# Dense-feature column of the layer-1 operand: its source buffer and its place in the Vector engine's spread step

A Trainium2 kernel in raw Bass, reviewed for correctness before it was run.

## The reference

~~~python
import numpy as np
import jax
import jax.numpy as jnp
def _softmax(x, axis=-1):
    return jax.nn.softmax(x, axis=axis)
def _gelu(x):
    return jax.nn.gelu(x, approximate=True)
def _silu(x):
    return jax.nn.silu(x)
def _sigmoid(x):
    return jax.nn.sigmoid(x)
def _layernorm(x, axis=-1, eps=1e-05):
    m = jnp.mean(x, axis=axis, keepdims=True)
    v = jnp.var(x, axis=axis, keepdims=True)
    return (x - m) / jnp.sqrt(v + eps)
def _scatter_add(tgt, idx, src, axis=0):
    return tgt.at[idx].add(src)
def _segment_sum(src, seg, n):
    return jax.ops.segment_sum(src, seg, n)
kernel_name = 'mk_dlrm_tower_d1_rec_r8_e173c3'
def setup_inputs(seed: int=0):
    np.random.seed(seed)
    _w = jnp.asarray
    def _rec_inputs():
        import jax
        import jax.numpy as jnp
        _tk = jax.random.key(seed)
        ids = jnp.stack([jax.random.randint(jax.random.fold_in(_tk, 200 + f), (512,), 0, v, jnp.int32) for f, v in enumerate([1250, 1250, 1250, 1250, 12500, 1250, 125000, 12500, 1250, 12500, 1250, 12500, 1000, 12500, 1000, 1250, 1250, 1250, 1000, 1000, 1250, 1250, 1000, 1250, 1250, 12500])], axis=1)
        tbl_0 = 0.05 * jax.random.normal(jax.random.fold_in(_tk, 500 + 0), (1250, 128), jnp.float32)
        tbl_1 = 0.05 * jax.random.normal(jax.random.fold_in(_tk, 500 + 1), (1250, 128), jnp.float32)
        tbl_2 = 0.05 * jax.random.normal(jax.random.fold_in(_tk, 500 + 2), (1250, 128), jnp.float32)
        tbl_3 = 0.05 * jax.random.normal(jax.random.fold_in(_tk, 500 + 3), (1250, 128), jnp.float32)
        tbl_4 = 0.05 * jax.random.normal(jax.random.fold_in(_tk, 500 + 4), (12500, 128), jnp.float32)
        tbl_5 = 0.05 * jax.random.normal(jax.random.fold_in(_tk, 500 + 5), (1250, 128), jnp.float32)
        tbl_6 = 0.05 * jax.random.normal(jax.random.fold_in(_tk, 500 + 6), (125000, 128), jnp.float32)
        tbl_7 = 0.05 * jax.random.normal(jax.random.fold_in(_tk, 500 + 7), (12500, 128), jnp.float32)
        tbl_8 = 0.05 * jax.random.normal(jax.random.fold_in(_tk, 500 + 8), (1250, 128), jnp.float32)
        tbl_9 = 0.05 * jax.random.normal(jax.random.fold_in(_tk, 500 + 9), (12500, 128), jnp.float32)
        tbl_10 = 0.05 * jax.random.normal(jax.random.fold_in(_tk, 500 + 10), (1250, 128), jnp.float32)
        tbl_11 = 0.05 * jax.random.normal(jax.random.fold_in(_tk, 500 + 11), (12500, 128), jnp.float32)
        tbl_12 = 0.05 * jax.random.normal(jax.random.fold_in(_tk, 500 + 12), (1000, 128), jnp.float32)
        tbl_13 = 0.05 * jax.random.normal(jax.random.fold_in(_tk, 500 + 13), (12500, 128), jnp.float32)
        tbl_14 = 0.05 * jax.random.normal(jax.random.fold_in(_tk, 500 + 14), (1000, 128), jnp.float32)
        tbl_15 = 0.05 * jax.random.normal(jax.random.fold_in(_tk, 500 + 15), (1250, 128), jnp.float32)
        tbl_16 = 0.05 * jax.random.normal(jax.random.fold_in(_tk, 500 + 16), (1250, 128), jnp.float32)
        tbl_17 = 0.05 * jax.random.normal(jax.random.fold_in(_tk, 500 + 17), (1250, 128), jnp.float32)
        tbl_18 = 0.05 * jax.random.normal(jax.random.fold_in(_tk, 500 + 18), (1000, 128), jnp.float32)
        tbl_19 = 0.05 * jax.random.normal(jax.random.fold_in(_tk, 500 + 19), (1000, 128), jnp.float32)
        tbl_20 = 0.05 * jax.random.normal(jax.random.fold_in(_tk, 500 + 20), (1250, 128), jnp.float32)
        tbl_21 = 0.05 * jax.random.normal(jax.random.fold_in(_tk, 500 + 21), (1250, 128), jnp.float32)
        tbl_22 = 0.05 * jax.random.normal(jax.random.fold_in(_tk, 500 + 22), (1000, 128), jnp.float32)
        tbl_23 = 0.05 * jax.random.normal(jax.random.fold_in(_tk, 500 + 23), (1250, 128), jnp.float32)
        tbl_24 = 0.05 * jax.random.normal(jax.random.fold_in(_tk, 500 + 24), (1250, 128), jnp.float32)
        tbl_25 = 0.05 * jax.random.normal(jax.random.fold_in(_tk, 500 + 25), (12500, 128), jnp.float32)
        _rk = jax.random.fold_in(_tk, 7)
        r_dense_features = -0.000520686 + 1.00062 * jax.random.normal(jax.random.fold_in(_rk, 101), (512, 128), jnp.float32)
        W_top1 = 0.0405887 * jax.random.normal(jax.random.fold_in(_tk, 801), (607, 512), jnp.float32)
        W_top2 = 0.0441942 * jax.random.normal(jax.random.fold_in(_tk, 802), (512, 256), jnp.float32)
        W_top3 = 0.0625 * jax.random.normal(jax.random.fold_in(_tk, 803), (256, 1), jnp.float32)
        b_top1 = jnp.zeros((512,), jnp.float32)
        b_top2 = jnp.zeros((256,), jnp.float32)
        return (r_dense_features, ids, tbl_0, tbl_1, tbl_2, tbl_3, tbl_4, tbl_5, tbl_6, tbl_7, tbl_8, tbl_9, tbl_10, tbl_11, tbl_12, tbl_13, tbl_14, tbl_15, tbl_16, tbl_17, tbl_18, tbl_19, tbl_20, tbl_21, tbl_22, tbl_23, tbl_24, tbl_25, W_top1, b_top1, W_top2, b_top2, W_top3)
    r_dense_features, ids, tbl_0, tbl_1, tbl_2, tbl_3, tbl_4, tbl_5, tbl_6, tbl_7, tbl_8, tbl_9, tbl_10, tbl_11, tbl_12, tbl_13, tbl_14, tbl_15, tbl_16, tbl_17, tbl_18, tbl_19, tbl_20, tbl_21, tbl_22, tbl_23, tbl_24, tbl_25, W_top1, b_top1, W_top2, b_top2, W_top3 = _rec_inputs()
    def _L0_rec_setup():
        import jax, jax.numpy as jnp
        import numpy as np
        NUM_SPARSE = 26
        EMBED_DIM = 128
        BATCH = 2048
        key = jax.random.key(seed)
        k1, k2 = jax.random.split(key)
        dense_features = jax.random.normal(k1, (BATCH, EMBED_DIM), dtype=jnp.float32)
        sparse_features = jax.random.normal(k2, (BATCH, NUM_SPARSE, EMBED_DIM), dtype=jnp.float32)
        return {'dense_features': dense_features, 'sparse_features': sparse_features}
    _L0_rec_all = _L0_rec_setup()
    _L0_rec_in = {k: v for k, v in _L0_rec_all.items() if k in ()}
    del _L0_rec_all
    return {'r_dense_features': r_dense_features, 'ids': ids, 'tbl_0': tbl_0, 'tbl_1': tbl_1, 'tbl_2': tbl_2, 'tbl_3': tbl_3, 'tbl_4': tbl_4, 'tbl_5': tbl_5, 'tbl_6': tbl_6, 'tbl_7': tbl_7, 'tbl_8': tbl_8, 'tbl_9': tbl_9, 'tbl_10': tbl_10, 'tbl_11': tbl_11, 'tbl_12': tbl_12, 'tbl_13': tbl_13, 'tbl_14': tbl_14, 'tbl_15': tbl_15, 'tbl_16': tbl_16, 'tbl_17': tbl_17, 'tbl_18': tbl_18, 'tbl_19': tbl_19, 'tbl_20': tbl_20, 'tbl_21': tbl_21, 'tbl_22': tbl_22, 'tbl_23': tbl_23, 'tbl_24': tbl_24, 'tbl_25': tbl_25, 'W_top1': W_top1, 'b_top1': b_top1, 'W_top2': W_top2, 'b_top2': b_top2, 'W_top3': W_top3}
def reference(r_dense_features, ids, tbl_0, tbl_1, tbl_2, tbl_3, tbl_4, tbl_5, tbl_6, tbl_7, tbl_8, tbl_9, tbl_10, tbl_11, tbl_12, tbl_13, tbl_14, tbl_15, tbl_16, tbl_17, tbl_18, tbl_19, tbl_20, tbl_21, tbl_22, tbl_23, tbl_24, tbl_25, W_top1, b_top1, W_top2, b_top2, W_top3):
    import jax
    import jax.numpy as jnp
    def _L0_rec_ref(dense_features, sparse_features):
        import jax, jax.numpy as jnp
        import numpy as np
        NUM_SPARSE = 26
        EMBED_DIM = 128
        BATCH = 2048
        F = NUM_SPARSE + 1
        combined = jnp.concatenate([dense_features[:, None, :], sparse_features], axis=1)
        interactions = jnp.einsum('bfd,bgd->bfg', combined, combined)
        iu, ju = jnp.triu_indices(F, k=1)
        interactions_flat = interactions[:, iu, ju]
        return jnp.concatenate([dense_features, interactions_flat], axis=1)
    e = jnp.stack([tbl_0[ids[:, 0]], tbl_1[ids[:, 1]], tbl_2[ids[:, 2]], tbl_3[ids[:, 3]], tbl_4[ids[:, 4]], tbl_5[ids[:, 5]], tbl_6[ids[:, 6]], tbl_7[ids[:, 7]], tbl_8[ids[:, 8]], tbl_9[ids[:, 9]], tbl_10[ids[:, 10]], tbl_11[ids[:, 11]], tbl_12[ids[:, 12]], tbl_13[ids[:, 13]], tbl_14[ids[:, 14]], tbl_15[ids[:, 15]], tbl_16[ids[:, 16]], tbl_17[ids[:, 17]], tbl_18[ids[:, 18]], tbl_19[ids[:, 19]], tbl_20[ids[:, 20]], tbl_21[ids[:, 21]], tbl_22[ids[:, 22]], tbl_23[ids[:, 23]], tbl_24[ids[:, 24]], tbl_25[ids[:, 25]]], axis=1)
    z = _L0_rec_ref(r_dense_features, e)
    z = z.reshape(z.shape[0], -1)
    h = jnp.concatenate([z, r_dense_features], axis=1)
    h = jnp.maximum(h @ W_top1 + b_top1, 0.0)
    h = jnp.maximum(h @ W_top2 + b_top2, 0.0)
    y = h @ W_top3
    return y
_drawn_inputs = setup_inputs
def setup_inputs(seed=0):
    import zlib
    import numpy as np
    out = dict(_drawn_inputs(seed))
    spreads = {'b_top1': (0.0, 0.1), 'b_top2': (0.0, 0.1)}
    factors = {}
    for name, (base, spread) in spreads.items():
        noise = np.random.default_rng([zlib.crc32(name.encode()), seed]).standard_normal(out[name].shape)
        drawn = base * np.exp(spread * noise) if base else spread * noise
        out[name] = jnp.asarray(drawn.astype(out[name].dtype))
    for name, factor in factors.items():
        out[name] = (out[name] * factor).astype(out[name].dtype)
    return out
~~~

## The kernel before

This version passed the check below.

~~~python
from contextlib import ExitStack
import concourse.bass as bass
from concourse import mybir
F32 = mybir.dt.float32
BF16 = mybir.dt.bfloat16
I32 = mybir.dt.int32
I16 = mybir.dt.int16
ALU = mybir.AluOpType
ACT = mybir.ActivationFunctionType
P = 128
BATCH = 512
TABLES = 26
FEATURES = TABLES + 1
HOT = (12, 14, 18, 19)
HOT_ROWS = 1000
HP = 125
HC = HOT_ROWS // HP
NHOT = len(HOT)
COLD = tuple(f for f in range(TABLES) if f not in HOT)
EXTRAS = 1 + NHOT
GB = 64
GROUPS = BATCH // GB
PAIRS = GROUPS // 2
PB = 2 * GB
GATHERS = len(COLD) // 2
BANKFULS = (4, 4, 3)
NB = len(BANKFULS)
SLOT = 32
QUADRANTS = P // SLOT
COLS = 28
STEPS = COLS // QUADRANTS
KT = STEPS + 1
FOURS = GB // QUADRANTS
ALL_TILES = (0, STEPS)
CUTS = [0] + [(EXTRAS + 2 * sum(BANKFULS[:c + 1])) // QUADRANTS for c in range(NB - 1)] + [STEPS]
CUT_TILES = [(CUTS[c], CUTS[c + 1]) for c in range(NB)]
H1, H2 = 512, 256
N1 = H1 // P
def dlrm_program(nc, ids, first_row, hot_ids, row_number, hot_tables, table, dense_t, eye, w1, w1_again, w2, b2, w3, y):
    with ExitStack() as ctx:
        def sb(name, shape, dt=F32):
            return ctx.enter_context(nc.sbuf_tensor(name, shape, dt))
        def ps(name, shape):
            return ctx.enter_context(nc.psum_tensor(name, shape, F32))
        def sem(name):
            return ctx.enter_context(nc.semaphore(name))
        ids_sb = sb("ids_sb", [P, GROUPS * GATHERS], I32)
        first_sb = sb("first_sb", [P, GATHERS])
        index = [sb(f"index{s}", [P, GATHERS], I32) for s in range(2)]
        rows = [sb(f"rows{s}", [P, GATHERS, P]) for s in range(2)]
        hot_ids_sb = sb("hot_ids_sb", [HP, NHOT * BATCH], I32)
        hot_ids_16 = sb("hot_ids_16", [HP, NHOT * BATCH], I16)
        row_number_sb = sb("row_number_sb", [HP, HC])
        hot_sb = sb("hot_sb", [HP, NHOT, HC, P])
        hot_rest = sb("hot_rest", [HP, NHOT, HC, P])
        hot_part = [sb(f"hot_part{i}", [HP, NHOT, HC, P], BF16) for i in range(3)]
        onehot = sb("onehot", [HP, HC, NHOT * PB], BF16)
        dense_sb = sb("dense_sb", [P, BATCH])
        eye_sb = sb("eye_sb", [P, P])
        feats = [sb(f"feats{s}", [P, GB, COLS]) for s in range(2)]
        dots = sb("dots", [P, KT, PB])
        w1_sb = sb("w1_sb", [P, KT, H1])
        w1_again_sb = sb("w1_again_sb", [P, H1])
        w2_sb = sb("w2_sb", [P, N1, H2])
        b2_sb = sb("b2_sb", [1, H2])
        ones = sb("ones", [1, P])
        w3_sb = sb("w3_sb", [P, H2])
        h1_sb = sb("h1_sb", [P, H1])
        weighted = sb("weighted", [P, H2])
        y_sb = sb("y_sb", [P, PAIRS])
        turned = [ps(f"turned{i}", [P, 512]) for i in range(NB)]
        gram = [ps(f"gram{s}", [P, 512]) for s in range(2)]
        h1_ps = ps("h1_ps", [P, H1])
        h2_ps = ps("h2_ps", [P, 512])
        hot_ps = ps("hot_ps", [P, NHOT, PB])
        ids_in = sem("ids_in")
        hot_ids_in = [sem(f"hot_ids_in{i}") for i in range(2)]
        row_number_in = sem("row_number_in")
        hot_in = [sem(f"hot_in{k}") for k in range(NHOT)]
        eye_in = sem("eye_in")
        dense_in = sem("dense_in")
        w1_in = sem("w1_in")
        w2_in = sem("w2_in")
        constants_set = sem("constants_set")
        w1_merged = sem("w1_merged")
        index_ready = sem("index_ready")
        index_taken = sem("index_taken")
        rows_in = [[sem(f"rows_in{s}_{c}") for c in range(NB)] for s in range(2)]
        rows_used = sem("rows_used")
        hot_ids_ready = sem("hot_ids_ready")
        onehot_ready = sem("onehot_ready")
        rest_ready = sem("rest_ready")
        part_ready = [sem(f"part_ready{i}") for i in range(3)]
        hot_mm = sem("hot_mm")
        turned_out = [sem(f"turned_out{i}") for i in range(2)]
        extras_placed = sem("extras_placed")
        gram_ready = sem("gram_ready")
        spread_act = sem("spread_act")
        spread_dve = sem("spread_dve")
        h1_mm = sem("h1_mm")
        h1_ready = sem("h1_ready")
        h2_mm = sem("h2_mm")
        y_ready = sem("y_ready")
        y_out = sem("y_out")
        block = ctx.enter_context(nc.Block())
        @block.sync
        def _(sp):
            sp.dma_start(ids_sb[:, :], ids).then_inc(ids_in, 16)
            sp.dma_start(row_number_sb[:, :], row_number).then_inc(row_number_in, 16)
            one_pair = NHOT * PB
            sp.dma_start(hot_ids_sb[:, 0:one_pair], hot_ids[0:one_pair].partition_broadcast(HP)).then_inc(hot_ids_in[0], 16)
            for k in range(NHOT):
                sp.dma_start(hot_sb[:, k, :, :], hot_tables[k].rearrange("(p c) d -> p c d", c=HC)).then_inc(hot_in[k], 16)
            sp.dma_start(eye_sb[:, :], eye).then_inc(eye_in, 16)
            sp.dma_start(hot_ids_sb[:, one_pair:], hot_ids[one_pair:].partition_broadcast(HP)).then_inc(hot_ids_in[1], 16)
            sp.dma_start(dense_sb[:, :], dense_t).then_inc(dense_in, 16)
            sp.dma_start(w1_again_sb[:, :], w1_again).then_inc(w1_in, 16)
            for t in range(KT):
                sp.dma_start(w1_sb[:, t, :], w1[:, t, :]).then_inc(w1_in, 16)
            sp.dma_start(w2_sb[:, :, :], w2).then_inc(w2_in, 16)
            sp.dma_start(b2_sb[:, :], b2).then_inc(w2_in, 16)
            sp.dma_start(w3_sb[:, :], w3.partition_broadcast(P)).then_inc(w2_in, 16)
            sp.wait_ge(y_ready, PAIRS)
            sp.dma_start(y, y_sb[:, :]).then_inc(y_out, 16)
            sp.wait_ge(y_out, 16)
        @block.gpsimd
        def _(pool):
            def gather(pair, s, first):
                g = pair * 2 + s
                pool.wait_ge(index_ready, g + 1)
                k = 0
                for c, n in enumerate(BANKFULS):
                    if not first:
                        pool.wait_ge(rows_used, (g - 2) * NB + c + 1)
                        pool.sem_inc(index_taken, 1)
                    elif c == 0:
                        pool.sem_inc(index_taken, 1)
                    for _ in range(n):
                        nc.gpsimd.indirect_dma_start(
                            rows[s][:, k, :], None, table,
                            bass.IndirectOffsetOnAxis(ap=index[s][:, k:k + 1], axis=0),
                        ).then_inc(rows_in[s][c], 16)
                        k += 1
            for s in range(2):
                gather(0, s, True)
            with pool.Fori(1, PAIRS) as pair:
                for s in range(2):
                    gather(pair, s, False)
        def place_turned(eng, copy, pair, r):
            s, c = r // NB, r % NB
            n = 2 * BANKFULS[c]
            f0 = EXTRAS + 2 * sum(BANKFULS[:c])
            eng.wait_ge(rows_used, pair * (2 * NB) + r + 1)
            copy(feats[s][:, :, f0:f0 + n].rearrange("p b f -> p f b"),
                 turned[c][:, 0:n * GB].rearrange("p (f b) -> p f b", b=GB)).then_inc(turned_out[r % 2], 1)
        def spread(eng, copy, done, pair, s, quadrants, tiles=ALL_TILES, turn=1):
            eng.wait_ge(gram_ready, pair * 2 + s + turn)
            t0, t1 = tiles
            for j in quadrants:
                mine = gram[s][SLOT * j:SLOT * j + FEATURES, 0:FOURS * COLS].rearrange("p (m i q) -> p m i q", i=STEPS, q=QUADRANTS)
                rows_of = min(FEATURES, QUADRANTS * t1)
                for q in range(QUADRANTS):
                    last = copy(dots[SLOT * q:SLOT * q + rows_of, t0:t1, s * GB + j:(s + 1) * GB:QUADRANTS]
                                .rearrange("p i m -> p m i"), mine[0:rows_of, :, t0:t1, q])
            last.then_inc(done, 1)
        @block.vector
        def _(dve):
            def make_index(pair, s, first):
                g = pair * 2 + s
                if not first:
                    for c in range(NB):
                        dve.wait_ge(rows_in[s][c], pair * (16 * BANKFULS[c]))
                nc.vector.tensor_tensor(index[s][:, :], ids_sb[:, bass.ds(g * GATHERS, GATHERS)], first_sb[:, :],
                                        ALU.add).then_inc(index_ready, 1)
            def make_onehot(pair):
                dve.wait_ge(hot_ids_ready, 2 if not isinstance(pair, int) or pair else 1)
                for c in range(HC):
                    nc.vector.tensor_scalar(onehot[:, c, :], hot_ids_16[:, bass.ds(pair * (NHOT * PB), NHOT * PB)],
                                            row_number_sb[:, c:c + 1], None, ALU.is_equal).then_inc(onehot_ready, 1)
            def split_rest(k, i, whole):
                dve.wait_ge(part_ready[i], k + 1)
                out, signal = (hot_rest, rest_ready) if i == 0 else (hot_part[2], part_ready[2])
                nc.vector.tensor_tensor(out[:, k, :, :], whole[:, k, :, :], hot_part[i][:, k, :, :],
                                        ALU.subtract).then_inc(signal, 1)
            def place_extras(pair):
                for s in range(2):
                    nc.vector.tensor_copy(feats[s][:, :, 0], dense_sb[:, bass.ds(pair * PB + s * GB, GB)])
                dve.wait_ge(hot_mm, pair + 1)
                for s in range(2):
                    nc.vector.tensor_copy(feats[s][:, :, 1:EXTRAS].rearrange("p b k -> p k b"),
                                          hot_ps[:, :, s * GB:(s + 1) * GB]).then_inc(extras_placed, 1)
            def spread_group(pair, s, tiles=ALL_TILES, turn=1):
                if tiles[0] == 0:
                    dve.wait_ge(gram_ready, pair * 2 + s + 1)
                    nc.vector.tensor_copy(dots[:, STEPS, s * GB:(s + 1) * GB],
                                          dense_sb[:, bass.ds(pair * PB + s * GB, GB)])
                spread(dve, nc.vector.tensor_copy, spread_dve, pair, s, (2, 3), tiles, turn)
            def finish(pair):
                dve.wait_ge(h2_mm, pair + 1)
                nc.vector.scalar_tensor_tensor(out=weighted[:, :], in0=h2_ps[:, 0:H2], scalar=0.0, in1=w3_sb[:, :],
                                               op0=ALU.max, op1=ALU.mult,
                                               accum_out=y_sb[:, bass.ds(pair, 1)]).then_inc(y_ready, 1)
            dve.wait_ge(ids_in, 32)
            make_index(0, 0, True)
            make_index(0, 1, True)
            dve.wait_ge(row_number_in, 16)
            make_onehot(0)
            split_rest(0, 0, hot_sb)
            for k in range(1, NHOT):
                split_rest(k, 0, hot_sb)
                split_rest(k - 1, 1, hot_rest)
            split_rest(NHOT - 1, 1, hot_rest)
            for s in range(2):
                nc.vector.memset(feats[s][:, :, FEATURES], 0.0).then_inc(constants_set, 1)
            nc.vector.memset(dots[:, :, :], 1.0).then_inc(constants_set, 1)
            nc.vector.memset(ones[:, :], 1.0).then_inc(constants_set, 1)
            place_turned(dve, nc.vector.tensor_copy, 0, 0)
            dve.wait_ge(dense_in, 16)
            place_extras(0)
            make_index(1, 0, False)
            place_turned(dve, nc.vector.tensor_copy, 0, 2)
            make_onehot(1)
            dve.wait_ge(constants_set, 4)
            spread_group(0, 0)
            dve.wait_ge(w1_in, 16 * (KT + 1))
            nc.vector.tensor_tensor(w1_sb[:, STEPS, :], w1_sb[:, STEPS, :], w1_again_sb[:, :],
                                    ALU.add).then_inc(w1_merged, 1)
            place_turned(dve, nc.vector.tensor_copy, 0, 4)
            make_index(1, 1, False)
            spread_group(0, 1)
            dve.wait_ge(w2_in, 48)
            with dve.Fori(1, PAIRS - 1) as pair:
                place_extras(pair)
                place_turned(dve, nc.vector.tensor_copy, pair, 0)
                make_onehot(pair + 1)
                make_index(pair + 1, 0, False)
                place_turned(dve, nc.vector.tensor_copy, pair, 2)
                spread_group(pair, 0)
                place_turned(dve, nc.vector.tensor_copy, pair, 4)
                make_index(pair + 1, 1, False)
                finish(pair - 1)
                spread_group(pair, 1)
            last = PAIRS - 1
            place_extras(last)
            place_turned(dve, nc.vector.tensor_copy, last, 0)
            place_turned(dve, nc.vector.tensor_copy, last, 2)
            spread_group(last, 0)
            finish(last - 1)
            spread_group(last, 1, CUT_TILES[0])
            place_turned(dve, nc.vector.tensor_copy, last, 4)
            for c in range(1, NB):
                spread_group(last, 1, CUT_TILES[c], 1 + c)
            finish(last)
        @block.scalar
        def _(act):
            def split_part(k, i, whole):
                if i == 0:
                    act.wait_ge(hot_in[k], 16)
                else:
                    act.wait_ge(rest_ready, k + 1)
                nc.scalar.copy(hot_part[i][:, k, :, :], whole[:, k, :, :]).then_inc(part_ready[i], 1)
            def relu_h1(pair):
                act.wait_ge(h1_mm, pair + 1)
                nc.scalar.activation(h1_sb[:, :], h1_ps[:, :], ACT.Relu).then_inc(h1_ready, 1)
            def cast_ids(i, ids_of):
                act.wait_ge(hot_ids_in[i], 16)
                nc.scalar.copy(hot_ids_16[:, ids_of], hot_ids_sb[:, ids_of]).then_inc(hot_ids_ready, 1)
            act.dma_start(first_sb[:, :], first_row).then_inc(ids_in, 16)
            cast_ids(0, slice(0, NHOT * PB))
            split_part(0, 0, hot_sb)
            for k in range(1, NHOT):
                split_part(k, 0, hot_sb)
                split_part(k - 1, 1, hot_rest)
            split_part(NHOT - 1, 1, hot_rest)
            cast_ids(1, slice(NHOT * PB, NHOT * BATCH))
            place_turned(act, nc.scalar.copy, 0, 1)
            place_turned(act, nc.scalar.copy, 0, 3)
            act.wait_ge(constants_set, 4)
            spread(act, nc.scalar.copy, spread_act, 0, 0, (0, 1))
            place_turned(act, nc.scalar.copy, 0, 5)
            spread(act, nc.scalar.copy, spread_act, 0, 1, (0, 1))
            def turned_and_spread(pair, tail):
                place_turned(act, nc.scalar.copy, pair, 1)
                relu_h1(pair - 1)
                spread(act, nc.scalar.copy, spread_act, pair, 0, (0, 1))
                place_turned(act, nc.scalar.copy, pair, 3)
                if tail:
                    for c in range(NB - 1):
                        spread(act, nc.scalar.copy, spread_act, pair, 1, (0, 1), CUT_TILES[c], 1 + c)
                place_turned(act, nc.scalar.copy, pair, 5)
                spread(act, nc.scalar.copy, spread_act, pair, 1, (0, 1), *((CUT_TILES[-1], NB) if tail else ()))
            with act.Fori(1, PAIRS - 1) as pair:
                turned_and_spread(pair, False)
            turned_and_spread(PAIRS - 1, True)
            relu_h1(PAIRS - 1)
        @block.tensor
        def _(pe):
            def hot_lookup(pair, tables):
                if tables[0] == 0:
                    pe.wait_ge(onehot_ready, HC * (pair + 1))
                for k in tables:
                    for i in range(3):
                        pe.wait_ge(part_ready[i], k + 1)
                        for c in range(HC):
                            last = nc.tensor.matmul(hot_ps[:, k, :], hot_part[i][:, k, c, :],
                                                    onehot[:, c, k * PB:(k + 1) * PB],
                                                    start=i == 0 and c == 0, stop=i == 2 and c == HC - 1)
                if tables[-1] == NHOT - 1:
                    last.then_inc(hot_mm, 1)
            def turn(pair, r, first):
                s, c = r // NB, r % NB
                pe.wait_ge(rows_in[s][c], (pair + 1) * (16 * BANKFULS[c]))
                if r >= NB:
                    pe.wait_ge(turned_out[(r - NB) % 2], pair * NB + (r - NB) // 2 + 1)
                elif not first:
                    pe.wait_ge(turned_out[(r + NB) % 2], (pair - 1) * NB + (r + NB) // 2 + 1)
                for i in range(BANKFULS[c]):
                    last = nc.tensor.transpose(turned[c][:, i * P:(i + 1) * P],
                                               rows[s][:, sum(BANKFULS[:c]) + i, :], eye_sb[:, :])
                last.then_inc(rows_used, 1)
            def form_dots(pair, s, tiles=ALL_TILES):
                pe.wait_ge(extras_placed, pair * 2 + s + 1)
                r = s * NB + (NB - 1 if tiles == ALL_TILES else CUT_TILES.index(tiles))
                for i in range(2):
                    pe.wait_ge(turned_out[i], pair * NB + (r - i) // 2 + 1)
                if tiles != ALL_TILES and tiles[0] > 0:
                    pe.wait_ge(spread_dve, pair * 2 + 1 + CUT_TILES.index(tiles))
                    pe.wait_ge(spread_act, pair * 2 + 1 + CUT_TILES.index(tiles))
                v0, v1 = (QUADRANTS * t for t in tiles)
                u1 = min(FEATURES, v1)
                for m in range(FOURS):
                    for j in range(QUADRANTS):
                        b = QUADRANTS * m + j
                        last = nc.tensor.matmul(gram[s][SLOT * j:SLOT * j + u1, m * COLS + v0:m * COLS + v1],
                                                feats[s][:, b, 0:u1], feats[s][:, b, v0:v1], start=True, stop=True)
                last.then_inc(gram_ready, 1)
            def layer1(pair, tiles, spreads=0):
                if spreads:
                    pe.wait_ge(spread_dve, pair * 2 + spreads)
                    pe.wait_ge(spread_act, pair * 2 + spreads)
                for t in tiles:
                    for n in range(N1):
                        last = nc.tensor.matmul(h1_ps[:, n * PB:(n + 1) * PB], w1_sb[:, t, n * P:(n + 1) * P], dots[:, t, :],
                                                start=t == STEPS and n == 0, stop=t == STEPS - 1, skip_group_check=True)
                if tiles[-1] == STEPS - 1:
                    last.then_inc(h1_mm, 1)
            def bias2(pair):
                if isinstance(pair, int) and pair:
                    pe.wait_ge(y_ready, pair)
                nc.tensor.matmul(h2_ps[:, 0:H2], ones[:, :], b2_sb[:, :], start=True, stop=False)
            def layer2(pair, chunks):
                if chunks[0] == 0:
                    pe.wait_ge(h1_ready, pair + 1)
                for n in chunks:
                    last = nc.tensor.matmul(h2_ps[:, 0:H2], h1_sb[:, n * PB:(n + 1) * PB], w2_sb[:, n, :],
                                            start=False, stop=n == N1 - 1)
                if chunks[-1] == N1 - 1:
                    last.then_inc(h2_mm, 1)
            hot_lookup(0, range(NHOT))
            pe.wait_ge(eye_in, 16)
            for r in range(NB):
                turn(0, r, True)
            pe.wait_ge(constants_set, 4)
            form_dots(0, 0)
            hot_lookup(1, (0,))
            turn(0, 3, True)
            hot_lookup(1, (1,))
            turn(0, 4, True)
            hot_lookup(1, (2,))
            turn(0, 5, True)
            pe.wait_ge(w2_in, 48)
            form_dots(0, 1)
            pe.wait_ge(w1_merged, 1)
            def first_half(pair):
                hot_lookup(pair, (3,))
                turn(pair, 0, False)
                layer1(pair - 1, (STEPS, 0, 1, 2), spreads=2)
                turn(pair, 1, False)
                layer1(pair - 1, (3, 4, 5))
                turn(pair, 2, False)
                layer1(pair - 1, (6,))
                form_dots(pair, 0)
                turn(pair, 3, False)
                bias2(pair - 1)
            with pe.Fori(1, PAIRS - 1) as pair:
                first_half(pair)
                layer2(pair - 1, (0, 1))
                hot_lookup(pair + 1, (0,))
                turn(pair, 4, False)
                layer2(pair - 1, (2, 3))
                hot_lookup(pair + 1, (1,))
                turn(pair, 5, False)
                hot_lookup(pair + 1, (2,))
                form_dots(pair, 1)
            last = PAIRS - 1
            first_half(last)
            layer2(last - 1, range(N1))
            form_dots(last, 1, CUT_TILES[0])
            turn(last, 4, False)
            layer1(last, (STEPS,) + tuple(range(*CUT_TILES[0])), spreads=2)
            form_dots(last, 1, CUT_TILES[1])
            turn(last, 5, False)
            layer1(last, range(*CUT_TILES[1]), spreads=3)
            bias2(last)
            form_dots(last, 1, CUT_TILES[2])
            layer1(last, range(*CUT_TILES[2]), spreads=4)
            layer2(last, range(N1))
def kernel(**inputs):
    import numpy as np
    import concourse.bacc as bacc
    from concourse.bass_utils import run_bass_kernel_spmd
    a = {k: np.asarray(v) for k, v in inputs.items()}
    cold = [a[f"tbl_{f}"] for f in COLD]
    starts = np.cumsum([0] + [len(t) for t in cold[:-1]]).astype(np.float32)
    ids = a["ids"][:, COLD].reshape(GROUPS, GB, GATHERS, 2).transpose(3, 1, 0, 2).reshape(P, GROUPS * GATHERS)
    first_row = np.repeat(starts.reshape(GATHERS, 2).T, GB, axis=0)
    hot_ids = a["ids"][:, HOT].reshape(PAIRS, PB, NHOT).transpose(0, 2, 1).reshape(-1)
    row_number = np.arange(HOT_ROWS, dtype=np.float32).reshape(HP, HC)
    slot = {0: 0}
    slot.update({1 + f: n for n, f in enumerate(HOT + COLD, 1)})
    w = a["W_top1"]
    w1 = np.zeros((P, KT, H1), np.float32)
    pair_row = P
    for f in range(FEATURES):
        for g in range(f + 1, FEATURES):
            u, v = sorted((slot[f], slot[g]))
            w1[SLOT * (v % QUADRANTS) + u, v // QUADRANTS] = w[pair_row]
            pair_row += 1
    w1[FEATURES, 0] = a["b_top1"]
    w1[:, STEPS] = w[0:P]
    arrays = {
        "ids": ids, "first_row": first_row, "hot_ids": hot_ids, "row_number": row_number,
        "hot_tables": np.stack([a[f"tbl_{f}"] for f in HOT]), "table": np.concatenate(cold, axis=0),
        "dense_t": a["r_dense_features"].T, "eye": np.eye(P, dtype=np.float32),
        "w1": w1, "w1_again": w[pair_row:pair_row + P],
        "w2": a["W_top2"].reshape(N1, P, H2).transpose(1, 0, 2),
        "b2": a["b_top2"].reshape(1, H2), "w3": a["W_top3"].reshape(H2),
    }
    arrays = {k: np.ascontiguousarray(v) for k, v in arrays.items()}
    nc = bacc.Bacc("TRN2", target_bir_lowering=False, num_devices=1)
    args = [nc.dram_tensor(k, v.shape, mybir.dt.from_np(v.dtype), kind="ExternalInput").ap() for k, v in arrays.items()]
    y = nc.dram_tensor("y", (P, PAIRS), F32, kind="ExternalOutput").ap()
    dlrm_program(nc, *args, y)
    result = run_bass_kernel_spmd(nc, [arrays], core_ids=[0])
    return result.results[0]["y"].T.reshape(BATCH, 1)
~~~

## The change

The last tile of `dots` holds the dense features that layer 1 multiplies by the merged dense weights. The change fills it from column 0 of `feats[s]`, where the dense features of the same group already sit for the dot products, and no longer from `dense_sb`. The copy moves into `spread`, behind the wait on `gram_ready` that is already there, so `spread_group` no longer needs its own wait. Only the Vector engine makes the copy, and only on the call that covers the first tiles.

~~~diff
--- before.py
+++ after.py
@@ -154,8 +154,11 @@
             copy(feats[s][:, :, f0:f0 + n].rearrange("p b f -> p f b"),
                  turned[c][:, 0:n * GB].rearrange("p (f b) -> p f b", b=GB)).then_inc(turned_out[r % 2], 1)
         def spread(eng, copy, done, pair, s, quadrants, tiles=ALL_TILES, turn=1):
             eng.wait_ge(gram_ready, pair * 2 + s + turn)
+            if done is spread_dve and tiles[0] == 0:
+                nc.vector.tensor_copy(dots[:, STEPS, s * GB:(s + 1) * GB],
+                                      feats[s][:, :, 0])
             t0, t1 = tiles
             for j in quadrants:
                 mine = gram[s][SLOT * j:SLOT * j + FEATURES, 0:FOURS * COLS].rearrange("p (m i q) -> p m i q", i=STEPS, q=QUADRANTS)
                 rows_of = min(FEATURES, QUADRANTS * t1)
@@ -189,12 +192,8 @@
                 for s in range(2):
                     nc.vector.tensor_copy(feats[s][:, :, 1:EXTRAS].rearrange("p b k -> p k b"),
                                           hot_ps[:, :, s * GB:(s + 1) * GB]).then_inc(extras_placed, 1)
             def spread_group(pair, s, tiles=ALL_TILES, turn=1):
-                if tiles[0] == 0:
-                    dve.wait_ge(gram_ready, pair * 2 + s + 1)
-                    nc.vector.tensor_copy(dots[:, STEPS, s * GB:(s + 1) * GB],
-                                          dense_sb[:, bass.ds(pair * PB + s * GB, GB)])
                 spread(dve, nc.vector.tensor_copy, spread_dve, pair, s, (2, 3), tiles, turn)
             def finish(pair):
                 dve.wait_ge(h2_mm, pair + 1)
                 nc.vector.scalar_tensor_tensor(out=weighted[:, :], in0=h2_ps[:, 0:H2], scalar=0.0, in1=w3_sb[:, :],
~~~

## The check

The check is the build for the chip, then a run in the instruction-level simulator with its race detector on. The run must end, and the outputs must be finite and agree with the reference within bounds. The ways it can end:

A. it passes
B. a data race: two accesses to the same memory (SBUF, PSUM or DRAM) that nothing orders, a PSUM bank conflict among them
C. a semaphore race: a wait that different increments can meet, or an increment or clear that is not ordered with a wait and can change what the wait sees
D. deadlock or hang: instructions wait on each other for ever, whether the build finds the cycle, the simulator stops, or the run times out
E. NaN or inf turns up in an output or on the way
F. wrong values: finite, but they differ from the reference by more than the check allows
G. a read of memory that was never written or still holds another tile's data, or an access out of bounds
H. the build refuses the kernel: no space, an operand or instruction that the hardware rules do not allow, or a check of the builder such as low-precision accumulation
I. the chip stops the program with an error

## The review, before the run

**What moved.** The old order on the Vector engine was a wait for `gram_ready >= pair*2+s+1`, the dense copy, the same wait again (`turn` is 1 whenever `tiles[0] == 0`), then eight spread copies. The new order is one wait, the copy, then the eight copies. The guard `done is spread_dve and tiles[0] == 0` excludes ScalarE's calls. It admits one call per group, including `spread_group(last, 1, CUT_TILES[0])`, whose tiles are (0, 3).

**Value and layout.** `place_extras(pair)` writes `feats[s][:, b, 0]` from `dense_sb[:, pair*PB + s*GB + b]` for all 64 values of b. The old copy read the same elements in the same order. Both views are [128, 64] in fp32, the source now with a step of 28 elements. Nothing else writes column 0: the hot rows take 1 to 4, the turned rows 5 to 26, and the memset 27.

**Read after write on one engine.** `feats` column 0 is written and now read by the Vector engine, and that write carries no increment. Engine order alone would not make this safe, as the Trainium skill's VectorE page says of the DRAIN.
- The write precedes the `hot_ps` copies, which raise `extras_placed` in order.
- PE waits `extras_placed >= pair*2+s+1` in `form_dots`, and its last matmul raises `gram_ready`.
- The Vector engine waits for that value just before the new copy.

The chain closes for both s. PE's own read of column 0 already relied on its first half.

**Write after read on `feats` column 0.** The next writer is `place_extras(pair+1)`, on the same engine.
- For s=0, the read is followed by `place_turned(pair, 4)`, which raises `turned_out[0]`. PE waits for that before `form_dots(pair, 1)`, whose `gram_ready` the Vector engine awaits, so a semaphore chain exists. In the last pair there is no later write.
- For s=1, the read in `spread_group(pair, 1)` is followed by eight copies, the loop edge and then the write, with no semaphore of the engine's own history between. The `w2_in` wait in the prologue is only a DMA wait.

Only program order protects the s=1 case. The engine's queue is strict FIFO, and an earlier read with eight instructions behind it precedes a later write. This is not the stale-read hazard. It would fail only if the detector demands a semaphore for a same-engine read followed by a write. This place deserves the least trust.

**`dots[:, STEPS, …]`.** The reader is PE's `layer1`, which waits `spread_dve >= pair*2+2`. The copy precedes the increment in engine order. The rewrite for the next pair follows `gram_ready >= 2*pair+1`, raised after `layer1(pair-1)` on PE. The initial memset is covered by `constants_set`, 4 increments. This is unchanged.

**Counts, four pairs.** `gram_ready` reaches 6 after three pairs, then 7, 8, 9, 10. The Vector waits in the last pair are 7, 8, 9, 10. `spread_dve` also ends at 10, against PE waits of 8, 9, 10. The removed wait consumed nothing, so no cycle or starved wait appears. The last `STEPS` tile is written before `spread_dve` reaches 8, which `layer1(last, …, spreads=2)` awaits.

**Concurrent accesses to `feats`.** ScalarE may write turned columns of `feats` around these copies, but those bytes are disjoint from column 0. The earlier version already had interleaved column writes by two engines.

**PSUM.** `gram` is still read by quadrants 0 and 1 on ScalarE and 2 and 3 on the Vector engine. The new copy touches only SBUF.

**Build rules.** The copy has one SBUF input starting at partition 0, and `feats[s][:, :, 0]` was already a legal operand. No new buffer is allocated.

**Uninitialised reads and numerics.** Column 0 is fully written before each read, and the copy is fp32 to fp32.

Chances: A 0.72, B 0.20, C 0.01, D 0.01, E 0.01, F 0.02, G 0.01, H 0.01, I 0.01.

Forecast: A

## The result

The version failed with a data race.

~~~text
RaceCondition: Single-core race (core 0)
WRITE(feats1) without proper synchronization with prior op READ(feats1) which is DVE instruction #50, but this WRITE is only synchronized with DVE instructions through #48.
Prior Instruction I-340 : DVE TensorCopy wait:S[gram_ready]>=2 out=[dt.float32@dots_set+960:[[1024, 128], [1, 64]]] in=[dt.float32@feats1_set:[[1792, 128], [28, 64]]] 
Current Instruction I-362 : DVE TensorCopy out=[dt.float32@feats1_set:[[1792, 128], [28, 64]]] in=[dt.float32@dense_sb_set:R[DVE_tmp_367][[512, 128], [1, 64]]] 
~~~

## The repair

A later version passed the same check. Against the failing version:

~~~diff
--- before.py
+++ after.py
@@ -185,13 +185,15 @@
                 out, signal = (hot_rest, rest_ready) if i == 0 else (hot_part[2], part_ready[2])
                 nc.vector.tensor_tensor(out[:, k, :, :], whole[:, k, :, :], hot_part[i][:, k, :, :],
                                         ALU.subtract).then_inc(signal, 1)
-            def place_extras(pair):
-                for s in range(2):
-                    nc.vector.tensor_copy(feats[s][:, :, 0], dense_sb[:, bass.ds(pair * PB + s * GB, GB)])
+            def place_extras(pair, first=False):
+                if not first:
+                    dve.wait_ge(spread_dve, pair * 2)
                 dve.wait_ge(hot_mm, pair + 1)
                 for s in range(2):
                     nc.vector.tensor_copy(feats[s][:, :, 1:EXTRAS].rearrange("p b k -> p k b"),
-                                          hot_ps[:, :, s * GB:(s + 1) * GB]).then_inc(extras_placed, 1)
+                                          hot_ps[:, :, s * GB:(s + 1) * GB])
+                    nc.vector.tensor_copy(feats[s][:, :, 0],
+                                          dense_sb[:, bass.ds(pair * PB + s * GB, GB)]).then_inc(extras_placed, 1)
             def spread_group(pair, s, tiles=ALL_TILES, turn=1):
                 spread(dve, nc.vector.tensor_copy, spread_dve, pair, s, (2, 3), tiles, turn)
             def finish(pair):
@@ -215,7 +217,7 @@
             nc.vector.memset(ones[:, :], 1.0).then_inc(constants_set, 1)
             place_turned(dve, nc.vector.tensor_copy, 0, 0)
             dve.wait_ge(dense_in, 16)
-            place_extras(0)
+            place_extras(0, True)
             make_index(1, 0, False)
             place_turned(dve, nc.vector.tensor_copy, 0, 2)
             make_onehot(1)
~~~

## Which parts matter

Each of these was run through the same check:

- only the part of the repair at lines 188 to 190 (from `def place_extras(pair):`) of the failing version: read memory that it had not written, or went out of bounds ("RuntimeError: Attempt to read data for sbuf tensor feats0 (id: 23) accessed memory that's partially uninitialized")
- only the part of the repair at lines 194 to 194 (from `hot_ps[:, :, s * GB:(s + 1) * GB]).then_inc(extras_placed, 1)`) of the failing version: failed with a data race ("RaceCondition: Single-core race (core 0) / WRITE(feats0) without proper synchronization with prior op WRITE(feats0) which is DVE instruction #24, but this WRITE is only synchronized with DVE instructions through #18. / Prior Instruction I-300 : DVE TensorCopy wait:S[dense_in]>=16 out=[dt.float32@feats0_set:[[1792, 128], [28, 64]]] in=[dt.float32@dense_sb_set:[[512, 128], [1, 64]]] ")
- the repair without its part at lines 194 to 194 (from `hot_ps[:, :, s * GB:(s + 1) * GB]).then_inc(extras_placed, 1)`) of the failing version: read memory that it had not written, or went out of bounds ("RuntimeError: Attempt to read data for sbuf tensor feats0 (id: 23) accessed memory that's partially uninitialized")
- the repair without its part at lines 218 to 218 (from `place_extras(0)`) of the failing version: passed the check

## Why

**The fault.** The dense copy now reads `feats[s][:, :, 0]`, a buffer that `place_extras` rewrites for every pair. The old source, `dense_sb`, is loaded once and never rewritten, so the old copy had no later writer to be ordered against. The Vector engine's own read must now finish before its next write of column 0. For s=1 no semaphore says so.

**Counting to the message.** Number the Vector instructions from 1:
- `make_index` twice: 1–2.
- `make_onehot(0)`: 3–10.
- `split_rest`: 11–18.
- Four memsets: 19–22.
- `place_turned(…, 0, 0)`: 23.
- `place_extras(0)`: 24–27, with the column-0 copies at 24 and 25.
- `make_index(1, 0, False)`: 28.
- `place_turned(…, 0, 2)`: 29.
- `make_onehot(1)`: 30–37.
- `spread_group(0, 0)`: 38–46.
- The `w1_sb` add: 47.
- `place_turned(…, 0, 4)`: 48.
- `make_index(1, 1, False)`: 49.
- The dense copy of `spread_group(0, 1)`: 50.

Number 50 is the tool's I-340, with `wait:S[gram_ready]>=2` and output `dots_set+960`, which is 7·128 + 64. Its eight spread copies are 51–58. In the first loop trip, pair 1, `place_extras` writes column 0 of `feats0` (59) and of `feats1` (60). The second is I-362.

The message counts how far the Vector engine's own instructions are proven complete by its waits. PE's `form_dots(0, 1)` waits for `turned_out[0]` to reach 3, and instruction 48 supplies the third increment. The wait on `gram_ready >= 2` therefore proves completion through #48, exactly as printed. Between 50 and 60 the one wait is `dve.wait_ge(w2_in, 48)`, and it concerns DMAs. The `hot_mm` wait comes after the column-0 writes. For s=0 the earlier read is number 38, inside the proven range, so only `feats1` is reported.

**The repair.** `dve.wait_ge(spread_dve, pair * 2)` at the head of `place_extras` supplies the missing order. Each `spread` call on the Vector engine raises `spread_dve` once, on its last copy. For pair 1 the value 2 proves completion through 58, which covers the read at 50. For the last pair the value 6 covers three pairs. This gives the write a real order and does not hide it from the check.

**The other lines.**
- The column-0 copy was deleted at lines 188–190 and put back at line 194 after the hot copy. These two parts depend on each other. Lines 188–190 alone leave column 0 unwritten, and so does the repair without line 194; both runs ended on uninitialised `feats0`.
- Line 194 alone writes column 0 twice within one call. It raced write against write with #24, proven only through #18 by way of `hot_mm`.
- `place_extras(0, True)` is not needed: the repair without it passed. With pair 0 the wait asks for a value of 0.

**Not settled.** No run has the wait alone, with the column-0 copies left where they were. The kernel before passed with those copies in that place, so the smallest repair is probably that one wait (not run). Whether the loop's back edge would order the same pair of accesses in later trips is not shown; the check stopped at the first trip.

## On a chip

Probably only the checker objects. By the count, nine Vector instructions lie between the read and the write, and the Trainium skill's "VectorE: DVE Perf Modes" page describes a pipeline flush after each operation and reports that one intervening operation removes the measured same-engine stale reads. That measurement is of a read after a write, so harmlessness for a write after a read is inferred and not run.

## The review in hindsight

The review found the faulty place and named the cause, but chose another letter. It wrote "Only program order protects the s=1 case" and called it the place deserving the least trust. It closed the suspicion with "The engine's queue is strict FIFO, and an earlier read with eight instructions behind it precedes a later write." That assumes that the check accepts engine order for a read followed by a write.

The code gave a hint against this. All four increments of `constants_set` come from the Vector engine's own memsets, yet the Vector engine runs `dve.wait_ge(constants_set, 4)` before `spread_group(0, 0)` overwrites `dots`. That is a same-engine order, there of a write after a write, made explicit by a semaphore.

The review had also refused engine order for the read after write and built a full chain for s=0. The same standard applied to s=1 finds `gram_ready` reaching back only to `place_turned(…, 0, 4)`, which comes before the new read.

## What to carry to other kernels

When a copy changes its source from a load-once buffer to one that is rewritten, list the next writer of the new source and find the wait that proves the read finished, even when reader and writer share an engine. In these runs the race detector did not accept the Vector engine's program order as a proof: it objected to a write ten instructions after a read, and to a second write three instructions after the first. Trace each wait back to the last instruction of the same engine that it proves complete, and compare that number with the read. In the repair here the missing order came from a wait on a semaphore that a later copy of the same engine increments.
